# A change to a kernel

A Trainium2 kernel in raw Bass. Each change is traced through the code before it is run; then its result is given, and at the end why.

## The inputs

From the reference program:

~~~python
kernel_name = 'mk_prb_d2_jaxref_r8_a8e5d1'
~~~

The reference program's inputs, by name, type and shape:

~~~text
L0_attn_x: float32 [4, 256, 256]
L0_attn_w_qkv: float32 [256, 6144]
L0_attn_w_gates: float32 [256, 16]
L0_attn_w_out: float32 [2048, 256]
L0_ffn_router_weight: float32 [16, 256]
L0_ffn_e_bias: float32 [16]
L0_ffn_w_up: float32 [16, 256, 128]
L0_ffn_w_down: float32 [16, 128, 256]
L0_ffn_shared_up: float32 [256, 512]
L0_ffn_shared_down: float32 [512, 256]
L1_attn_Wq: float32 [2048, 256]
L1_attn_Wk: float32 [2048, 256]
L1_attn_Wv: float32 [2048, 256]
L1_attn_Wo: float32 [256, 2048]
L1_ffn_router_w: float32 [8, 256]
L1_ffn_gate_w: float32 [8, 704, 256]
L1_ffn_up_w: float32 [8, 704, 256]
L1_ffn_down_w: float32 [8, 256, 704]
~~~

## The kernel

This version passes the check below. Parts that the changes do not touch are left out, as marked.

~~~python
from contextlib import ExitStack
import concourse.bass as bass
from concourse import mybir
F32 = mybir.dt.float32
F32R = mybir.dt.float32r
U32 = mybir.dt.uint32
ALU = mybir.AluOpType
ACT = mybir.ActivationFunctionType
X_AXIS = mybir.AxisListType.X
P = 128
D = 256
KC = D // P
# ... lines 13 to 16 left out
HEADS = 16
PAIRS = HEADS // 2
E0, SHARED, E1 = 16, 4, 8
UNITS = E0 + SHARED
FULL, TAIL = 5, 64
CH = FULL + 1
ROWS = 2 * P
SLOTS = 2 * TOK // ROWS + E1 - 1
ZERO_BLOCKS = 2 * SLOTS // (PAIRS - 2)
JOBS = CH // 2
JOB_COLS = [2 * KC * 2 * P] * (JOBS - 1) + [KC * 2 * P + KC * P]
JOB_AT = [sum(JOB_COLS[:k]) for k in range(JOBS)]
# ... lines 29 to 34 left out
def bass_two_layers(nc, x_d, const_d, alibi_d, qk_d, v_d, o_d, router_d, up_d, down_d, gu_d, down1_d,
                    route_d, sorted_d, outputs_d, out_d):
    with ExitStack() as ctx:
# ... lines 38 to 50 left out
        qk_w = region(0, 2, 2, KC, 2 * P)
        v_w = region(2048, 2, KC, 2 * P)
# ... lines 53 to 64 left out
        router_w = sb("router_w", [P, 2, KC, 32], F32R)
# ... lines 66 to 76 left out
        qk_raw = sb("qk_raw", [P, 2, KC * 2 * P])
        v_raw = sb("v_raw", [P, KC * 2 * P])
# ... lines 79 to 86 left out
        router_raw = sb("router_raw", [P, KC, 32])
# ... lines 88 to 125 left out
        coef = sb("coef", [P, TILES, UNITS])
# ... lines 127 to 138 left out
        proj_bank, score_bank, prt_bank, z_bank = (0, 1), (2, 3), (4, 5), (6, 7)
# ... lines 140 to 147 left out
        gu_loaded, down1_loaded = [sem(f"gu_loaded{k}") for k in range(JOBS)], sem("down1_loaded")
# ... lines 149 to 155 left out
        qk_w_hi, qk_w_split = sem("qk_w_hi"), sem("qk_w_split")
        v_w_hi, v_w_split = sem("v_w_hi"), sem("v_w_split")
# ... lines 158 to 162 left out
        router_hi, router_split = sem("router_hi"), sem("router_split")
# ... lines 164 to 169 left out
        o_done, o_added = sem("o_done"), sem("o_added")
# ... lines 171 to 184 left out
        last_jobs = [(u, 2 * half + i) for half in range(2) for u in (UNITS - 2, UNITS - 1) for i in range(2)]
        block = ctx.enter_context(nc.Block())
        @block.sync
        def _(sp):
# ... lines 189 to 192 left out
            for L in range(2):
                W = 32 if L == 0 else E1
                def load_qk(h, s):
                    sp.dma_start(qk_raw[:, s, :], qk_d[L][h]).then_inc(qk_loaded[s], 16)
                def load_v(p):
                    sp.dma_start(v_raw[:, :], v_d[L][p]).then_inc(v_loaded, 16)
# ... lines 199 to 202 left out
                if L == 1:
                    sp.wait_ge(qk_w_split, HEADS)
                    sp.wait_ge(v_w_split, PAIRS)
                load_qk(0, 0)
                sp.dma_start(router_raw[:, :, 0:W], router_d[L]).then_inc(router_loaded, 16)
                load_v(0)
                load_qk(1, 1)
                if L == 1:
                    sp.wait_ge(o_w_split, PAIRS)
# ... lines 212 to 223 left out
                def next_pair(p, first=False):
                    sp.wait_ge(qk_w_split, 2 * p + (L * HEADS + 1))
                    load_qk(2 * p + 2, 0)
                    sp.wait_ge(v_w_split, p + (L * PAIRS + 1))
                    load_v(p + 1)
                    sp.wait_ge(qk_w_split, 2 * p + (L * HEADS + 2))
                    load_qk(2 * p + 3, 1)
                    if not first:
                        sp.wait_ge(o_w_split, p + L * PAIRS)
# ... lines 233 to 239 left out
                with sp.Fori(1, PAIRS - 1) as p:
# ... lines 241 to 245 left out
                sp.wait_ge(o_w_split, L * PAIRS + PAIRS - 1)
                load_o(PAIRS - 1)
                if L == 0:
                    with sp.Fori(0, UNITS // 2 - 1) as i:
# ... lines 250 to 254 left out
                else:
# ... lines 256 to 265 left out
                    for s in range(2):
                        sp.wait_ge(scores_done, 4 * (2 * HEADS - 1 + s))
# ... lines 268 to 282 left out
        def _(pe):
# ... lines 284 to 300 left out
            def router(L, half):
                W = 32 if L == 0 else E1
                if half == 0:
                    pe.wait_ge(router_split, L + 1)
                for t in range(4 * half, 4 * half + 4):
                    for kc in range(KC):
                        last = product(psum[:, 6, t * W:(t + 1) * W], xn_tile(kc, t),
                                       (router_w[:, 0, kc, 0:W], router_w[:, 1, kc, 0:W]), kc == 0, kc == KC - 1)
                if half == 1:
                    last.then_inc(logits_done, 1)
            def project_qk(L, p, s, before, turning=None, jobs=range(4)):
                head = 2 * p + (L * HEADS + s)
                for j in jobs:
# ... lines 314 to 316 left out
                    if j == 0:
                        pe.wait_ge(qk_w_split, head + 1)
# ... lines 319 to 322 left out
                    for kc in range(KC):
                        w = tuple(qk_w[:, s, i, kc, c * P:(c + 1) * P] for i in range(2))
                        last = product(psum[:, proj_bank[j % 2], :], w, xn_half(kc, half), kc == 0, kc == KC - 1)
                    last.then_inc(qk_done, 1)
            def project_v(L, p):
                pair = p + L * PAIRS
                pe.wait_ge(v_w_split, pair + 1)
                for j in range(4):
# ... lines 331 to 334 left out
                    for i in range(2):
                        t = 2 * j + i
                        for kc in range(KC):
                            w = tuple(v_w[:, k, kc, :] for k in range(2))
# ... lines 339 to 341 left out
            def project_out(L, p, before):
                pair = p + L * PAIRS
                pe.wait_ge(o_w_split, pair + 1)
                pe.wait_ge(z_split, 4 * pair + 4)
                for j in range(4):
                    if j < 2:
                        pe.wait_ge(before[0], before[1] + j)
                    else:
                        pe.wait_ge(o_added, 4 * pair + (j - 1))
# ... lines 351 to 357 left out
            def scores(head, s, b, first):
# ... lines 359 to 362 left out
                bank = psum[:, score_bank[b % 2], :]
# ... lines 364 to 388 left out
            def place_tokens(pair):
# ... lines 390 to 392 left out
                out = psum[:, score_bank[1], :]
# ... lines 394 to 402 left out
            def pair_steps(L, p, first=False, last=False, placing=False):
                pair = p + L * PAIRS
# ... lines 405 to 408 left out
                    for b in (0, 1):
                        attend(2 * pair - 1, pair - 1, 1, b, False)
                for b in (2, 3):
                    scores(2 * pair, 0, b, start)
                if not first:
                    for b in (2, 3):
                        attend(2 * pair - 1, pair - 1, 1, b, False)
                project_v(L, p)
                project_qk(L, p, 1, (v_copied, 4 * pair + 3), (2 * pair, start))
                if placing:
                    place_tokens(pair)
                scores(2 * pair + 1, 1, 0, False)
                if placing:
                    pe.wait_ge(placed_read, 1)
                scores(2 * pair + 1, 1, 1, False)
                if first:
                    pe.wait_ge(logits_copied, L + 1)
                for b in (0, 1):
                    attend(2 * pair, pair, 0, b, start)
                for b in (2, 3):
# ... lines 429 to 442 stand in the diff
                for b in range(SEQS):
                    attend(L * HEADS + HEADS - 1, L * PAIRS + PAIRS - 1, 1, b, False)
            def up(u, s, first):
                pe.wait_ge(up_w_split, u + 1)
                for half in range(2):
                    if not first:
                        pe.wait_ge(relu_done, 2 * u + (half - 3))
                    for kc in range(KC):
                        w = tuple(up_w[:, s, i, kc, :] for i in range(2))
                        last = product(psum[:, up_bank[2 * s + half], :], w, xn_half(kc, half), kc == 0, kc == KC - 1)
                    last.then_inc(up_done, 1)
            def down_two(u, s, j, n, first):
                pe.wait_ge(hid_split, 2 * u + (j // 2 + 1))
                if not first:
                    pe.wait_ge(y_added, n - 3)
                for i in range(2):
                    t = 2 * j + i
                    h = tuple(h0_p[:, s, k, t * P:(t + 1) * P] for k in range(2))
                    last = product(psum[:, down_bank[n % 4 if isinstance(n, int) else j], i * D:(i + 1) * D],
                                   h, (down_w[:, s, 0, :], down_w[:, s, 1, :]), True, True)
# ... lines 463 to 467 left out
            def turn_rows(s, parity, bank):
                pe.wait_ge(xs_loaded[parity], 16 * s + (32 - 16 * parity))
                if isinstance(s, int) and s == 0:
                    pe.wait_ge(scores_read, 8 * HEADS)
                if not (isinstance(s, int) and s < 3):
                    pe.wait_ge(xs_split, s - 1)
                for kc in range(KC):
                    for i in range(2):
                        last = nc.tensor.transpose(psum[:, bank, kc * ROWS + i * P:kc * ROWS + (i + 1) * P],
                                                   xs[:, parity, i, kc * P:(kc + 1) * P], ident)
                last.then_inc(xs_turned, 1)
            def gate_up(s, parity, k):
                n = JOBS * s + k
                bank = 2 * ((JOBS * parity + k) % 2)
                if k == 0:
                    pe.wait_ge(xs_split, s + 1)
                pe.wait_ge(gu_w_split, n + 1)
                if not (isinstance(s, int) and JOBS * s + k < 2):
                    pe.wait_ge(mul_done, n - 1)
                for c in (2 * k, 2 * k + 1):
                    parts_of = 2 if c < FULL else 1
                    for g in range(parts_of):
                        for kc in range(KC):
                            col = c * KC * 2 * P + kc * parts_of * P + g * P
                            last = product(psum[:, up_bank[bank + c % 2], g * ROWS:(g + 1) * ROWS],
                                           (gu_w[:, 0, col:col + P], gu_w[:, 1, col:col + P]),
                                           (xs_t[:, parity, 0, kc, :], xs_t[:, parity, 1, kc, :]),
                                           kc == 0, kc == KC - 1)
                last.then_inc(gu_done, 1)
            def down1(s, parity, weights=down1_w):
                pe.wait_ge(down1_w_split, s + 1)
                pe.wait_ge(hid1_split, JOBS * s + JOBS)
# ... lines 500 to 506 left out
                last.then_inc(down1_done, 1)
            def slot(s, parity):
                gate_up(s, parity, 0)
                turn_rows(s + 1, 1 - parity, 7 - parity)
                gate_up(s, parity, 1)
                down1(s - 1, 1 - parity)
                gate_up(s, parity, 2)
            for L in range(2):
                before = None if L == 0 else (o_added, 4 * PAIRS - 1)
                turn_xn(L, 0)
                pe.wait_ge(xn_split, 4 * L + 2)
                project_qk(L, 0, 0, before, jobs=(0, 1))
                turn_xn(L, 1)
                router(L, 0)
                pe.wait_ge(xn_split, 4 * L + 4)
                project_qk(L, 0, 0, before, jobs=(2, 3))
                router(L, 1)
                pair_steps(L, 0, first=True)
                if L == 1:
                    pair_steps(L, 1, placing=True)
# ... lines 527 to 535 stand in the diff
                    project_out(L, PAIRS - 1, (relu_done, 1))
                    down(0, 0, True)
                    pe.wait_ge(o_added, 4 * PAIRS)
                    up(2, 0, False)
                    down(1, 1, False)
                    with pe.Fori(1, UNITS // 2 - 1) as i:
                        up(2 * i + 1, 1, False)
                        down(2 * i, 0, False)
                        up(2 * i + 2, 0, False)
                        down(2 * i + 1, 1, False)
                    up(UNITS - 1, 1, False)
                    for n, (u, j) in enumerate(last_jobs):
                        if n in (0, 2):
# ... lines 549 to 555 stand in the diff
                    turn_rows(1, 1, 7)
                    pe.wait_ge(o_added, 8 * PAIRS)
                    gate_up(0, 0, 2)
                    pe.wait_ge(pad_zero, 2)
                    slot(1, 1)
                    with pe.Fori(1, (SLOTS - 1) // 2) as i:
                        slot(2 * i, 0)
                        slot(2 * i + 1, 1)
                    for k in range(JOBS):
                        gate_up(SLOTS - 1, 0, k)
                    down1(SLOTS - 2, 1)
                    down1(SLOTS - 1, 0, last_down_w)
        @block.scalar
        def _(act):
            def hi_part(dst, src):
                return nc.scalar.activation(dst, src, ACT.Copy)
            def split_router(L):
                W = 32 if L == 0 else E1
                act.wait_ge(router_loaded, 16 * (L + 1))
                if L == 1:
                    act.wait_ge(logits_done, 1)
                hi_part(router_w[:, 0, :, 0:W], router_raw[:, :, 0:W]).then_inc(router_hi, 1)
            def split_qk(L, p, s, old):
                head = 2 * p + (L * HEADS + s)
                act.wait_ge(qk_loaded[s], 16 * p + 16 * (L * PAIRS + 1))
                if old:
                    act.wait_ge(qk_done, 4 * head - 4)
                hi_part(qk_w[:, s, 0, :, :].rearrange("p a b -> p (a b)"), qk_raw[:, s, :]).then_inc(qk_w_hi, 1)
            def split_v(L, p, old):
                pair = p + L * PAIRS
                act.wait_ge(v_loaded, 16 * pair + 16)
                if old:
                    act.wait_ge(v_done, 4 * pair)
                hi_part(v_w[:, 0, :, :].rearrange("p a b -> p (a b)"), v_raw[:, :]).then_inc(v_w_hi, 1)
            def split_o(L, p, old):
                pair = p + L * PAIRS
# ... lines 592 to 595 left out
            def split_up(u, s, old):
                act.wait_ge(up_loaded[s], 8 * u + (16 - 8 * s))
                if old:
                    act.wait_ge(up_done, 2 * u - 2)
                hi_part(up_w[:, s, 0, :, :].rearrange("p a b -> p (a b)"), up_raw[:, s, :]).then_inc(up_w_hi, 1)
# ... lines 601 to 605 left out
            def split_gu(s, k):
                act.wait_ge(gu_loaded[k], 16 * s + 16)
                if not (isinstance(s, int) and s == 0):
                    act.wait_ge(gu_done, JOBS * s + (k - JOBS + 1))
                cols = slice(JOB_AT[k], JOB_AT[k] + JOB_COLS[k])
                hi_part(gu_w[:, 0, cols], gu_raw[:, cols]).then_inc(gu_w_hi, 1)
            def split_down1(s, weights=down1_w):
                act.wait_ge(down1_loaded, 16 * s + 16)
                if isinstance(s, int) and s == SLOTS - 1:
                    act.wait_ge(gu_done, JOBS * s + 2)
# ... lines 616 to 618 left out
            def take_rows(s, parity, bank):
                act.wait_ge(xs_turned, s + 1)
                hi_part(xs_t[:, parity, 0, :, :].rearrange("p c r -> p (c r)"), psum[:, bank, :]).then_inc(xs_hi, 1)
# ... lines 622 to 625 left out
            def softcap(head):
                for b in range(SEQS):
                    act.wait_ge(scores_done, 4 * head + (b + 1))
                    nc.scalar.activation(sc[:, b, :], psum[:, score_bank[b % 2], 0:3 * P], ACT.Tanh,
                                         scale=SCALE / CAP).then_inc(scores_read, 1)
            def exponentials(L, head, b):
                if L == 0:
                    act.wait_ge(masked, 4 * head + (b + 1))
                else:
                    act.wait_ge(negmax_ready, 4 * (head - HEADS) + (b + 1))
# ... lines 636 to 660 left out
            def pair_steps(L, p, first=False, last=False):
                pair = p + L * PAIRS
                def weights0():
                    if not last:
                        split_qk(L, p + 1, 0, True)
                    if not first:
                        split_o(L, p - 1, not (isinstance(p, int) and p == 1))
                def weights1():
                    if not last:
                        split_qk(L, p + 1, 1, True)
                        split_v(L, p + 1, True)
                if L == 0:
                    softcap(2 * pair)
                if L == 1:
                    weights0()
                exponentials(L, 2 * pair, 0)
                exponentials(L, 2 * pair, 1)
                copy_v(pair, 0)
                exponentials(L, 2 * pair, 2)
                copy_v(pair, 1)
                copy_v(pair, 2)
                exponentials(L, 2 * pair, 3)
                copy_v(pair, 3)
                if L == 0:
# ... lines 685 to 712 stand in the diff
                    for b in range(SEQS):
                        copy_turned(2 * pair + 1, b)
            def hidden_by_half(u, s):
                for half in range(2):
                    n = 2 * u + (half + 1)
                    act.wait_ge(up_done, n)
                    nc.scalar.activation(hid[:, half, :], psum[:, up_bank[2 * s + half], :],
                                         ACT.Relu).then_inc(relu_done, 1)
                    act.wait_ge(relu_done, n)
                    nc.scalar.activation(hid[:, half, :], hid[:, half, :], ACT.Square).then_inc(square_done, 1)
                    act.wait_ge(square_done, n)
                    hi_part(h0_p[:, s, 0, half * HALF:(half + 1) * HALF], hid[:, half, :]).then_inc(hid_hi, 1)
            def hidden(u, s):
                for half in range(2):
                    act.wait_ge(up_done, 2 * u + (half + 1))
                    nc.scalar.activation(hid[:, half, :], psum[:, up_bank[2 * s + half], :],
                                         ACT.Relu).then_inc(relu_done, 1)
                for half in range(2):
                    act.wait_ge(relu_done, 2 * u + (half + 1))
                    nc.scalar.activation(hid[:, half, :], hid[:, half, :], ACT.Square).then_inc(square_done, 1)
# ... lines 733 to 735 left out
            def unit(u, s, up_old, down_old):
                split_up(u + 1, 1 - s, up_old)
# ... lines 738 to 740 left out
            def silu(s, parity, k):
                n, at = JOBS * s + k, (JOBS * parity + k) % 2
                act.wait_ge(gu_done, n + 1)
                if not (isinstance(s, int) and JOBS * s + k < 2):
# ... lines 745 to 747 left out
            def take_hidden(s, parity, k):
                act.wait_ge(mul_done, JOBS * s + (k + 1))
                at = (JOBS * parity + k) % 2
                if k < JOBS - 1:
# ... lines 752 to 762 left out
            def slot(s, parity):
                silu(s, parity, 0)
                take_hidden(s - 1, 1 - parity, 2)
                split_gu(s + 1, 0)
                take_rows(s + 1, 1 - parity, 7 - parity)
                silu(s, parity, 1)
                take_hidden(s, parity, 0)
                split_gu(s + 1, 1)
                take_hidden(s, parity, 1)
                copy_outputs(s - 1, 1 - parity)
                split_down1(s)
                silu(s, parity, 2)
                split_gu(s + 1, 2)
            def last_slot(s):
                silu(s, 0, 0)
                take_hidden(s - 1, 1, 2)
                silu(s, 0, 1)
                take_hidden(s, 0, 0)
                split_down1(s, last_down_w)
                silu(s, 0, 2)
                take_hidden(s, 0, 1)
                take_hidden(s, 0, 2)
                copy_outputs(s - 1, 1)
# ... lines 786 to 797 stand in the diff
                    for kc in range(KC):
                        act.wait_ge(xn_turned, 4 * L + 2 * half + kc + 1)
                        hi_part(xn_t[:, 0, kc, half * HALF:(half + 1) * HALF],
                                psum[:, 2 + 2 * half + kc, :]).then_inc(xn_hi, 1)
                split_v(L, 0, False)
                split_qk(L, 0, 1, False)
                copy_qk(L * HEADS, 0, jobs=(2, 3))
                act.wait_ge(logits_copied, L + 1)
                if L == 0:
                    nc.scalar.activation(sig[:, :, :], logits[:, :, :], ACT.Exp, scale=-1.0).then_inc(logits_exp, 1)
                else:
                    nc.scalar.activation(sig[:, :, 0:E1], logits[:, :, 0:E1], ACT.Exp).then_inc(logits_exp, 1)
                pair_steps(L, 0, first=True)
                with act.Fori(1, PAIRS - 1) as p:
                    pair_steps(L, p)
                pair_steps(L, PAIRS - 1, last=True)
                if L == 0:
                    hidden(0, 0)
                    take_z(end, PAIRS - 1, 1, False)
                    split_down(0, 0, False)
                    unit(1, 1, True, False)
                    with act.Fori(1, UNITS // 2 - 1) as i:
                        unit(2 * i, 0, True, True)
                        unit(2 * i + 1, 1, True, True)
                    unit(UNITS - 2, 0, True, True)
                    split_down(UNITS - 1, 1, True)
                    act.wait_ge(hid_split, 2 * (UNITS - 1))
                    hidden_by_half(UNITS - 1, 1)
                else:
                    silu(0, 0, 0)
                    take_z(end, 2 * PAIRS - 1, 1, False)
                    split_gu(1, 0)
                    silu(0, 0, 1)
                    take_hidden(0, 0, 0)
                    split_gu(1, 1)
                    take_rows(1, 1, 7)
# ... lines 834 to 836 left out
                    split_gu(1, 2)
# ... lines 838 to 843 left out
        def _(pool):
# ... lines 845 to 849 left out
            nc.gpsimd.memset(zeros, 0.0).then_inc(zeros_set, 1)
            pool.wait_ge(const_loaded, 16)
            with pool.Fori(0, HEADS) as head:
                for b in range(SEQS):
                    mask(head, b)
            def lo_part(dst, src, hi):
                return nc.gpsimd.tensor_tensor(dst, src, hi.bitcast(F32), ALU.subtract)
            def split_up(u, s):
                pool.wait_ge(up_w_hi, u + 1)
                lo_part(up_w[:, s, 1, :, :].rearrange("p a b -> p (a b)"), up_raw[:, s, :],
                        up_w[:, s, 0, :, :].rearrange("p a b -> p (a b)")).then_inc(up_w_split, 1)
            def split_down(u, s):
                pool.wait_ge(down_w_hi, u + 1)
                lo_part(down_w[:, s, 1, :], down_raw[:, s, :], down_w[:, s, 0, :]).then_inc(down_w_split, 1)
            split_up(0, 0)
            split_up(1, 1)
            with pool.Fori(0, UNITS // 2 - 1) as i:
                split_down(2 * i, 0)
                split_up(2 * i + 2, 0)
                split_down(2 * i + 1, 1)
# ... lines 870 to 875 stand in the diff
            for t in range(TILES):
                for choice_no in range(2):
                    nc.gpsimd.indirect_dma_start(sorted_d, bass.IndirectOffsetOnAxis(token_row[:, choice_no, t:t + 1], 0),
                                                 xn[1][:, t, :], None).then_inc(sorted_rows, 16)
                    pool.wait_ge(sorted_rows, 32 * t + (16 * choice_no + 16))
            def gather_gu(s):
                for k in range(JOBS):
                    if s > 0:
                        pool.wait_ge(gu_w_split, JOBS * (s - 1) + k + 1)
                    nc.gpsimd.indirect_dma_start(gu_raw[:, JOB_AT[k]:JOB_AT[k] + JOB_COLS[k]], None, gu_d[k],
                                                 bass.IndirectOffsetOnAxis(weight_row[:, s:s + 1], 0)
                                                 ).then_inc(gu_loaded[k], 16)
            def gather_down(s):
                if s > 0:
                    pool.wait_ge(down1_w_split, s)
                nc.gpsimd.indirect_dma_start(down1_raw[:, :], None, down1_d,
                                             bass.IndirectOffsetOnAxis(weight_row[:, s:s + 1], 0)
                                             ).then_inc(down1_loaded, 16)
            gather_gu(0)
            gather_down(0)
            pool.wait_ge(qk_done, 8 * HEADS)
# ... lines 897 to 912 left out
        def _(dve):
# ... lines 914 to 918 left out
            def lo_part(dst, src, hi):
                return nc.vector.tensor_tensor(dst, src, hi.bitcast(F32), ALU.subtract)
            def split_router(L):
                W = 32 if L == 0 else E1
                dve.wait_ge(router_hi, L + 1)
                lo_part(router_w[:, 1, :, 0:W], router_raw[:, :, 0:W], router_w[:, 0, :, 0:W]).then_inc(router_split, 1)
            def split_qk(L, p, s):
                head = 2 * p + (L * HEADS + s)
                dve.wait_ge(qk_w_hi, head + 1)
                lo_part(qk_w[:, s, 1, :, :].rearrange("p a b -> p (a b)"), qk_raw[:, s, :],
                        qk_w[:, s, 0, :, :].rearrange("p a b -> p (a b)")).then_inc(qk_w_split, 1)
            def split_v(L, p):
                dve.wait_ge(v_w_hi, p + (L * PAIRS + 1))
                lo_part(v_w[:, 1, :, :].rearrange("p a b -> p (a b)"), v_raw[:, :],
                        v_w[:, 0, :, :].rearrange("p a b -> p (a b)")).then_inc(v_w_split, 1)
            def split_o(L, p):
                dve.wait_ge(o_w_hi, p + (L * PAIRS + 1))
                lo_part(o_w[:, 1, :, :].rearrange("p a b -> p (a b)"), o_raw[:, :],
                        o_w[:, 0, :, :].rearrange("p a b -> p (a b)")).then_inc(o_w_split, 1)
            def split_gu(s, k):
                dve.wait_ge(gu_w_hi, JOBS * s + (k + 1))
                cols = slice(JOB_AT[k], JOB_AT[k] + JOB_COLS[k])
                lo_part(gu_w[:, 1, cols], gu_raw[:, cols], gu_w[:, 0, cols]).then_inc(gu_w_split, 1)
            def split_down1(s, weights=down1_w):
                dve.wait_ge(down1_w_hi, s + 1)
                lo_part(weights[:, 1, :, :].rearrange("p a b -> p (a b)"), down1_raw[:, :],
                        weights[:, 0, :, :].rearrange("p a b -> p (a b)")).then_inc(down1_w_split, 1)
            def take_rows(s, parity, bank):
                dve.wait_ge(xs_hi, s + 1)
                lo_part(xs_t[:, parity, 1, :, :].rearrange("p c r -> p (c r)"), psum[:, bank, :],
                        xs_t[:, parity, 0, :, :].rearrange("p c r -> p (c r)")).then_inc(xs_split, 1)
            def variances(L, half):
# ... lines 951 to 953 left out
                for t in tiles:
                    if L == 1 and t % 2 == 0:
                        dve.wait_ge(y_added, 4 * (UNITS - 2) + last_jobs.index((UNITS - 1, t // 2)) + 1)
# ... lines 957 to 976 left out
            def split_xn(L, half):
                for kc in range(KC):
                    dve.wait_ge(xn_hi, 4 * L + 2 * half + kc + 1)
                    cols = slice(half * HALF, (half + 1) * HALF)
                    lo_part(xn_t[:, 1, kc, cols], psum[:, 2 + 2 * half + kc, :],
# ... lines 982 to 993 left out
            def router_scores(L):
# ... lines 995 to 998 left out
                if L == 0:
                    nc.vector.memset(coef[:, :, E0:UNITS], 1.0).then_inc(logits_copied, 1)
# ... lines 1001 to 1052 left out
            def read_places():
# ... lines 1054 to 1056 left out
                nc.vector.tensor_copy(position, psum[:, score_bank[1], 0:n])
                nc.vector.tensor_copy(count, psum[:, score_bank[1], n:n + E1]).then_inc(placed_read, 1)
# ... lines 1059 to 1093 left out
            def clip_scores(head, two):
                for b in two:
                    dve.wait_ge(scores_done, 4 * head + (b + 1))
                    nc.vector.tensor_scalar(sc[:, b, :], psum[:, score_bank[b % 2], 0:3 * P], -CLIP / SCALE,
                                            CLIP / SCALE, ALU.max, ALU.min).then_inc(scores_read, 1)
            def bias_and_max(head, b, s):
                own = head - HEADS
# ... lines 1101 to 1118 left out
            def softmax(L, p, s, adding=None):
                head = 2 * p + (L * HEADS + s)
# ... lines 1121 to 1142 left out
            def take_z(head, s):
                for j in range(2):
                    dve.wait_ge(z_hi, 2 * head + (j + 1))
                    cols = slice(j * HALF, (j + 1) * HALF)
                    lo_part(z_p[:, s, 1, cols], psum[:, z_bank[j], :], z_p[:, s, 0, cols]).then_inc(z_split, 1)
            def add_out(pair, j):
                dve.wait_ge(o_done, 4 * pair + (j + 1))
                x2 = x_sb[:, 2 * j:2 * j + 2, :].rearrange("p a b -> p (a b)")
                nc.vector.tensor_tensor(x2, psum[:, proj_bank[j % 2], :], x2, ALU.add).then_inc(o_added, 1)
            def pair_steps(L, p, first=False, last=False, placing=False):
                pair = p + L * PAIRS
                if L == 1:
                    clip_scores(2 * pair, (0, 1))
                    dve.wait_ge(alibi_loaded[0], 16 * p + 16)
                    dve.wait_ge(scores_read, 8 * pair + 2)
                    if not last:
                        split_qk(L, p + 1, 0)
                softmax(L, p, 0)
                if L == 0 and not last:
                    split_qk(L, p + 1, 0)
                if not first:
                    split_o(L, p - 1)
                if L == 0 and first:
                    choose0_groups()
                if L == 0 and last:
# ... lines 1168 to 1173 stand in the diff
                    read_places()
                if L == 1:
                    clip_scores(2 * pair + 1, (0, 1))
                    dve.wait_ge(alibi_loaded[1], 16 * p + 16)
                    dve.wait_ge(scores_read, 8 * pair + 6)
                    if not last:
                        split_qk(L, p + 1, 1)
                softmax(L, p, 1, adding=None if first else pair - 1)
                if not last:
                    if L == 0:
                        split_qk(L, p + 1, 1)
                    split_v(L, p + 1)
                if L == 0 and first:
                    choose0_rank(0)
# ... lines 1188 to 1202 stand in the diff
                for half in halves:
                    dve.wait_ge(hid_hi, 2 * u + (half + 1))
                    cols = slice(half * HALF, (half + 1) * HALF)
                    lo_part(h0_p[:, s, 1, cols], hid[:, half, :], h0_p[:, s, 0, cols]).then_inc(hid_split, 1)
            def add_two(u, j, n):
                dve.wait_ge(down_done, n + 1)
                if isinstance(n, int) and n < 4:
                    dve.wait_ge(o_added, 4 * (PAIRS - 1) + j + 1)
                elif isinstance(n, int) and n >= 4 * (UNITS - 2):
                    dve.wait_ge(y_added, n - 1)
                else:
                    dve.wait_ge(y_added, n - 3)
                for i in range(2):
                    t = 2 * j + i
                    last = nc.vector.scalar_tensor_tensor(
                        out=x_sb[:, t, :], in0=psum[:, down_bank[n % 4 if isinstance(n, int) else j], i * D:(i + 1) * D],
                        scalar=coef[:, t, bass.ds(u, 1)], in1=x_sb[:, t, :], op0=ALU.mult, op1=ALU.add)
                last.then_inc(y_added, 1)
            def add_unit(u):
                for j in range(4):
                    add_two(u, j, 4 * u + j)
# ... lines 1224 to 1226 left out
            def multiply(s, parity, k):
                n, at = JOBS * s + k, (JOBS * parity + k) % 2
                dve.wait_ge(silu_done, n + 1)
                if not (isinstance(s, int) and JOBS * s + k < 2):
                    dve.wait_ge(hid1_split, n - 1)
                if k < JOBS - 1:
# ... lines 1233 to 1240 left out
            def take_hidden(s, parity, k):
                dve.wait_ge(hid1_hi, JOBS * s + (k + 1))
                at = (JOBS * parity + k) % 2
                if k < JOBS - 1:
                    last = lo_part(h1_p[:, parity, 1, 2 * k:2 * k + 2, :], hid1[:, at, :, :],
                                   h1_p[:, parity, 0, 2 * k:2 * k + 2, :])
                else:
                    lo_part(h1_p[:, parity, 1, 2 * k, :], hid1[:, at, 0, :], h1_p[:, parity, 0, 2 * k, :])
                    last = lo_part(h1_p[0:TAIL, parity, 1, FULL, :], hid1[0:TAIL, at, 1, :],
                                   h1_p[0:TAIL, parity, 0, FULL, :])
                last.then_inc(hid1_split, 1)
            def slot(s, parity):
                multiply(s, parity, 0)
                take_hidden(s - 1, 1 - parity, 2)
                split_gu(s + 1, 0)
                take_rows(s + 1, 1 - parity, 7 - parity)
                multiply(s, parity, 1)
                take_hidden(s, parity, 0)
                split_gu(s + 1, 1)
                take_hidden(s, parity, 1)
                split_down1(s)
                multiply(s, parity, 2)
                split_gu(s + 1, 2)
            def last_slot(s):
                multiply(s, 0, 0)
                take_hidden(s - 1, 1, 2)
                multiply(s, 0, 1)
                take_hidden(s, 0, 0)
                split_down1(s, last_down_w)
                take_hidden(s, 0, 1)
                multiply(s, 0, 2)
                take_hidden(s, 0, 2)
            def add_choice(choice_no, t):
                dve.wait_ge(y_loaded[choice_no][t], 16)
                if choice_no == 0:
                    dve.wait_ge(final, t + 1)
                nc.vector.scalar_tensor_tensor(out=x_sb[:, t, :], in0=y_back[:, t, choice_no, :],
                                               scalar=weight[:, choice_no, t:t + 1], in1=x_sb[:, t, :],
                                               op0=ALU.mult, op1=ALU.add).then_inc(final, 1)
            for L in range(2):
                variances(L, 0)
                normalise_x(L, 0)
# ... lines 1283 to 1289 stand in the diff
                    variances(L, 1)
                else:
                    variances(L, 1)
# ... lines 1293 to 1302 stand in the diff
                    pair_steps(L, 1, placing=True)
                with dve.Fori(1 + L, PAIRS - 1) as p:
                    pair_steps(L, p)
                pair_steps(L, PAIRS - 1, last=True)
                end = L * HEADS + HEADS - 1
                def add_last_out():
                    for j in range(4):
                        add_out(L * PAIRS + PAIRS - 1, j)
                if L == 0:
                    hidden_lo(0, 0)
                    take_z(end, 1)
                    add_last_out()
                    unit(1, 1)
                    with dve.Fori(1, UNITS // 2 - 1) as i:
                        unit(2 * i, 0)
                        unit(2 * i + 1, 1)
                    unit(UNITS - 2, 0)
                    for n in range(4):
                        if n < 2:
                            hidden_lo(UNITS - 1, 1, halves=(n,))
                        add_two(*last_jobs[n], 4 * (UNITS - 2) + n)
                else:
                    multiply(0, 0, 0)
                    take_z(end, 1)
# ... lines 1327 to 1334 stand in the diff
                    split_down1(0)
                    split_gu(1, 2)
                    slot(1, 1)
                    with dve.Fori(1, (SLOTS - 1) // 2) as i:
                        slot(2 * i, 0)
                        slot(2 * i + 1, 1)
                    last_slot(SLOTS - 1)
                    dve.wait_ge(o_added, 8 * PAIRS)
                    for choice_no in (1, 0):
                        for t in range(TILES):
                            add_choice(choice_no, t)
def kernel(L0_attn_x, L0_attn_w_qkv, L0_attn_w_gates, L0_attn_w_out, L0_ffn_router_weight, L0_ffn_e_bias,
           L0_ffn_w_up, L0_ffn_w_down, L0_ffn_shared_up, L0_ffn_shared_down, L1_attn_Wq, L1_attn_Wk, L1_attn_Wv,
           L1_attn_Wo, L1_ffn_router_w, L1_ffn_gate_w, L1_ffn_up_w, L1_ffn_down_w):
    import numpy as np
    import concourse.bacc as bacc
    from concourse.bass_utils import run_bass_kernel_spmd
    def a(v):
        return np.asarray(v)
    def chunks(w):
        return w.reshape(KC, P, -1).transpose(1, 0, 2)
    def attention_weights(wq, wk, wv, wo):
        q, k = (chunks(w).reshape(P, KC, HEADS, P).transpose(2, 0, 1, 3) for w in (wq, wk))
        qk = np.concatenate([q, k], axis=3).reshape(HEADS, P, KC * 2 * P)
        v = chunks(wv).reshape(P, KC, PAIRS, 2 * P).transpose(2, 0, 1, 3).reshape(PAIRS, P, KC * 2 * P)
        o = wo.reshape(PAIRS, 2, P, D).transpose(0, 2, 1, 3).reshape(PAIRS, P, 2 * D)
        return qk, v, o
    HD = HEADS * P
# ... lines 1363 to 1368 left out
    ups = ups.reshape(UNITS, KC, P, P).transpose(0, 2, 1, 3).reshape(UNITS, P, KC * P)
# ... lines 1370 to 1390 left out
    start = 2.0 ** (-8.0 / HEADS)
    slopes = np.array([start * start ** i for i in range(HEADS)], np.float32).astype(np.float64)
# ... lines 1393 to 1408 left out
    gu_d = [give(f"w_gate_up1_{k}", gu[:, JOB_AT[k]:JOB_AT[k] + JOB_COLS[k]]) for k in range(JOBS)]
# ... lines 1410 to 1417 left out
~~~

## The check

Each version is built for the chip and then run in the instruction-level simulator with its race detector on. The run must end, and the outputs must be finite and agree with the reference within bounds. A version can fail by a data race, a semaphore race, a deadlock, NaN or inf, wrong values, a read of memory that it has not written, or a refusal by the build. The simulator fills memory that was never written with NaN and refuses most reads of bytes that still belong to an earlier tile.

## Change 1, to the kernel above

~~~diff
--- before.py
+++ after.py
@@ -429,14 +429,19 @@
                     scores(2 * pair + 1, 1, b, False)
                 for b in (2, 3):
                     attend(2 * pair, pair, 0, b, start)
+                if L == 1 and last:
+                    turn_rows(0, 0, score_bank[0])
                 if not first:
                     project_out(L, p - 1, (qk_copied, 8 * pair + 7))
                 if not last:
                     project_qk(L, p + 1, 0, (qk_copied, 8 * pair + 7) if first else (o_added, 4 * pair - 1),
                                (2 * pair + 1, False))
                 else:
-                    if L == 1:
-                        turn_rows(0, 0, score_bank[0])
+                    pe.wait_ge(o_added, 4 * pair)
+                    if L == 0:
+                        up(0, 0, True)
+                    else:
+                        gate_up(0, 0, 0)
                     for b in range(SEQS):
                         turn_probs(2 * pair + 1, False, b)
             def attend_last(L):
@@ -527,9 +532,7 @@
                 with pe.Fori(1 + L, PAIRS - 1) as p:
                     pair_steps(L, p)
                 pair_steps(L, PAIRS - 1, last=True)
-                pe.wait_ge(o_added, 4 * (L * PAIRS + PAIRS - 1))
-                if L == 0:
-                    up(0, 0, True)
+                if L == 0:
                     attend_last(L)
                     pe.wait_ge(scores_read, 4 * HEADS)
                     up(1, 1, True)
@@ -549,7 +552,6 @@
                             pe.wait_ge(down_w_split, u + 1)
                         down_two(u, u % 2, j, 4 * (UNITS - 2) + n, False)
                 else:
-                    gate_up(0, 0, 0)
                     attend_last(L)
                     gate_up(0, 0, 1)
                     project_out(L, PAIRS - 1, (mul_done, 1))
@@ -685,28 +687,28 @@
                     weights0()
                 if L == 1 and last:
                     split_gu(0, 0)
+                    split_gu(0, 1)
                 if not first:
                     take_z(2 * pair - 1, pair - 1, 1, False)
                 copy_qk(2 * pair + 1, 1, turning=2 * pair)
                 if L == 0:
                     softcap(2 * pair + 1)
+                if L == 0 and last:
+                    split_up(0, 0, False)
+                    split_up(1, 1, False)
                 if L == 1:
                     weights1()
                 for b in range(SEQS):
                     exponentials(L, 2 * pair + 1, b)
                 if L == 0:
                     weights1()
-                if L == 0 and last:
-                    split_up(0, 0, False)
-                    split_up(1, 1, False)
                 if L == 1 and last:
-                    for k in range(1, JOBS):
-                        split_gu(0, k)
+                    take_rows(0, 0, score_bank[0])
                 take_z(2 * pair, pair, 0, not first)
                 if last:
                     split_o(L, p, True)
                 if L == 1 and last:
-                    take_rows(0, 0, score_bank[0])
+                    split_gu(0, 2)
                 if not last:
                     copy_qk(2 * pair + 2, 0, turning=2 * pair + 1)
                 else:
@@ -786,12 +788,15 @@
                 copy_outputs(s, 0)
             for L in range(2):
                 end = L * HEADS + HEADS - 1
+                if L == 1:
+                    split_qk(L, 0, 0, False)
                 for half in range(2):
                     act.wait_ge(var_ready, 2 * L + half + 1)
                     tiles = slice(4 * half, 4 * half + 4)
                     nc.scalar.activation(std[:, tiles], var_eps[:, tiles], ACT.Sqrt).then_inc(std_ready, 1)
                     if half == 0:
-                        split_qk(L, 0, 0, False)
+                        if L == 0:
+                            split_qk(L, 0, 0, False)
                     else:
                         split_router(L)
                         copy_qk(L * HEADS, 0, jobs=(0, 1))
@@ -870,6 +875,17 @@
                 split_up(2 * i + 3, 1)
             split_down(UNITS - 2, 0)
             split_down(UNITS - 1, 1)
+            for s in range(2):
+                pool.wait_ge(qk_w_hi, HEADS + s + 1)
+                lo_part(qk_w[:, s, 1, :, :].rearrange("p a b -> p (a b)"), qk_raw[:, s, :],
+                        qk_w[:, s, 0, :, :].rearrange("p a b -> p (a b)")).then_inc(qk_w_split, 1)
+                if s == 0:
+                    pool.wait_ge(router_hi, 2)
+                    lo_part(router_w[:, 1, :, 0:E1], router_raw[:, :, 0:E1],
+                            router_w[:, 0, :, 0:E1]).then_inc(router_split, 1)
+                    pool.wait_ge(v_w_hi, PAIRS + 1)
+                    lo_part(v_w[:, 1, :, :].rearrange("p a b -> p (a b)"), v_raw[:, :],
+                            v_w[:, 0, :, :].rearrange("p a b -> p (a b)")).then_inc(v_w_split, 1)
             pool.wait_ge(rows_ready, 1)
             pool.wait_ge(zeros_stored, 16 * 2 * (SLOTS + 1))
             pool.wait_ge(xn_ready, 2 * TILES)
@@ -1168,6 +1184,7 @@
                     choose0_rank(4)
                 if L == 1 and last:
                     split_gu(0, 0)
+                    split_gu(0, 1)
                 if not first:
                     take_z(2 * pair - 1, 1)
                 if placing:
@@ -1188,15 +1205,14 @@
                 if L == 1 and first:
                     choose1()
                 if L == 1 and last:
-                    for k in range(1, JOBS):
-                        split_gu(0, k)
+                    take_rows(0, 0, score_bank[0])
                 take_z(2 * pair, 0)
                 if placing:
                     choose_rows()
                 if last:
                     split_o(L, p)
                 if L == 1 and last:
-                    take_rows(0, 0, score_bank[0])
+                    split_gu(0, 2)
                 if L == 0 and last:
                     choose0_weights()
             def hidden_lo(u, s, halves=(0, 1)):
@@ -1283,7 +1299,6 @@
                 if L == 1:
                     for n in range(4, 6):
                         add_two(*last_jobs[n], 4 * (UNITS - 2) + n)
-                    split_qk(L, 0, 0)
                     split_xn(L, 0)
                     for n in range(6, 8):
                         add_two(*last_jobs[n], 4 * (UNITS - 2) + n)
@@ -1293,10 +1308,12 @@
                     split_qk(L, 0, 0)
                     split_xn(L, 0)
                 normalise_x(L, 1)
-                split_router(L)
+                if L == 0:
+                    split_router(L)
                 split_xn(L, 1)
-                split_v(L, 0)
-                split_qk(L, 0, 1)
+                if L == 0:
+                    split_v(L, 0)
+                    split_qk(L, 0, 1)
                 router_scores(L)
                 pair_steps(L, 0, first=True)
                 if L == 1:
@@ -1327,8 +1344,8 @@
                     split_gu(1, 0)
                     multiply(0, 0, 1)
                     take_hidden(0, 0, 0)
+                    add_last_out()
                     split_gu(1, 1)
-                    add_last_out()
                     take_rows(1, 1, 7)
                     multiply(0, 0, 2)
                     take_hidden(0, 0, 1)
~~~

### Trace

1. The diff, in order.
- PE `pair_steps`: `turn_rows(0, 0, score_bank[0])` (bank 2) moves ahead of `project_out`. In the last pair, `o_added >= 4 * pair` and then `up(0, 0, True)` or `gate_up(0, 0, 0)` move ahead of `turn_probs`.
- PE main: the old wait, `up` and `gate_up(0, 0, 0)` are removed.
- ACT `pair_steps`: `split_gu(0, 1)`, both `split_up` and `take_rows(0, ...)` move earlier, and `split_gu(0, 2)` follows `split_o`.
- ACT main: the layer 1 `split_qk(1, 0, 0)` precedes the `var_ready` wait.
- Pool: new low parts for head 16, the layer 1 router, v of pair 8, and head 17. They increment `qk_w_split`, `router_split` and `v_w_split`.
- DVE `pair_steps`: `split_gu` and `take_rows` move as on ACT.
- DVE main: the four layer 1 first splits are removed, and `add_last_out` moves one place ahead of `split_gu(1, 1)`.

2. `turn_rows(0, 0, 2)`. Does bank 2 still hold scores? The function waits `scores_read, 8 * HEADS` = 128 = 4*32, so every score block has been read. Its rows need `xs_loaded[0] >= 32`, which does not depend on PE's later work. `project_out` uses banks 0 and 1. The bank is then read by `take_rows`, first on ACT and then on DVE behind `xs_hi >= 1`. `xs_hi` follows `xs_turned`, and ACT and DVE reach it in the same place in their orders. That access closes.

3. The last pair on PE. `o_added >= 4 * pair` asks for 28 in layer 0 and 60 in layer 1. `project_out(L, 6)` is issued just before, and DVE adds it in `softmax(L, p, 1, adding=pair - 1)`. That softmax works on scores issued earlier on PE. The placement of the adds is in left-out lines 1121 to 1142, so the position inside the softmax is not visible. Nothing printed makes the softmax need `turn_probs`.
`gate_up(0, 0, 0)` waits `xs_split >= 1` and `gu_w_split >= 1`. DVE does `split_gu(0, 0)` and then `take_rows` after the softmax, before `take_z(2 * pair, 0)`. ACT does likewise after its exponentials. No printed wait there needs `turn_probs`, so no cycle appears.
`up(0, 0, True)` waits `up_w_split >= 1` from Pool, which follows `up_w_hi` from ACT. ACT now issues that before the exponentials. It closes.

4. `split_gu(0, 1)` now comes before `copy_qk` of head 31. Does `gu_w` share bytes with `qk_w` slot 1? The layout of `gu_w` is in left-out lines 53 to 64, so this cannot be decided from the printed text.
The semaphore order still matches on both engines: jobs 0, 1, 2 give `gu_w_hi` and `gu_w_split` 1, 2, 3.

5. ACT's early `split_qk(1, 0, 0, False)`. Its load waits on SP for `qk_w_split >= HEADS`, so the layer 0 splits have finished. It waits `qk_loaded[0] >= 144`. The slot 0 weights of head 14 were read long before, since ACT has passed the units behind `up_done`, which PE issues after them. It closes.

6. Pool operands. `qk_raw`, `qk_w`, `router_*` and `v_*` are SBUF tensors, and the subtract is the form Pool already runs. No PSUM operand is involved. `router_split` 2 and `router_hi` 2 pair up. Pool's first step waits `qk_w_hi >= 17`, issued by ACT without needing Pool's later scatters. No deadlock.

7. Each changed semaphore now has two incrementing engines. For `v_w_split`, DVE makes 1 to 8, Pool makes 9, and DVE makes 10 onward. The load for pair 9 is issued after SP's `v_w_split >= p + (L * PAIRS + 1)` = 9, so DVE's 10 follows Pool's 9. For `router_split`, DVE's 1 precedes Pool's 2 through `router_hi >= 2`, for which ACT waits `logits_done`, and PE's router waited for 1.

8. `qk_w_split`: DVE makes 1 to 16, Pool makes 17 (head 16) and 18 (head 17), and DVE resumes with head 18. Pool's 17 follows DVE's 16, because SP waits for 16 before loading head 16. Does DVE's increment for head 18 follow Pool's for head 17?
- SP `next_pair(0)` in layer 1: `sp.wait_ge(qk_w_split, 17)`, then `load_qk(2, 0)`. Head 16's increment is enough.
- ACT `split_qk(1, 1, 0, True)`: waits `qk_loaded[0] >= 160` and `qk_done >= 4*18 - 4 = 68`, which is heads 0 to 16. Its own high part of head 17 came earlier, but that is the high part only.
- DVE `pair_steps(1, 0)`: `clip_scores(16, (0, 1))`, the alibi, `scores_read >= 66`, then `split_qk(1, 1, 0)` behind `qk_w_hi >= 19`. The first two score blocks of head 16 come from head 16's projection, while PE's `project_qk(L, p, 1, ...)` with its wait of 18 follows the scores for b = 2, 3.
- `router_scores` depends on Pool's router low part, but Pool issues v and head 17 after that one. So it orders neither.

9. The removed DVE line `split_qk(L, 0, 1)` gave this order by DVE's program order. No printed wait replaces it. Two increments, Pool's for head 17 and DVE's for head 18, are unordered when the count is 17.

10. Who waits there? PE for head 17: `pe.wait_ge(qk_w_split, head + 1)` = 18. The value 18 can come from DVE's head 18 while Pool is still writing `qk_w[:, 1, 1]`. SP's `sp.wait_ge(qk_w_split, 2 * p + (L * HEADS + 2))` = 18 is the same, and it lets `load_qk(3, 1)` overwrite `qk_raw[:, 1]` while Pool reads it. Left-out lines 212 to 223 and 233 to 239 on SP could hold further waits, but none of the printed ones reaches head 17's low part. The Trainium skill describes the engines as parallel streams joined only through semaphores, so Pool's usual earliness is no order.

11. The rest. On DVE, `add_last_out` before `split_gu(1, 1)` waits `o_done` of `project_out(L, PAIRS - 1, (mul_done, 1))`. PE issues this after `gate_up(0, 0, 1)`, which needs only job 1 of slot 0, and `multiply(0, 0, 0)` has run. `split_o` and both z parts precede it. No cycle.

12. Weighing. The printed code shows one fault: the 18 of `qk_w_split` can be met by different increments, from Pool and from DVE. The data races on `qk_w` and `qk_raw` slot 1 are its consequence and would be met after the wait itself. The unseen `gu_w` layout is a weaker suspicion and lies later in the run. The forecast is a semaphore race at the start of layer 1.

Verdict before the run: it fails with a semaphore race (chance of passing: 13 in 100).

### Result

The version failed with a semaphore race.

~~~text
SemaphoreRace: DVE (I-6034) increments semaphore 151:qk_w_split from 18 to 19 and is not ordered after SP (I-200)'s wait for it >= 18, which can be met by Pool (I-4818) (incremented it to 18) and also by this update: on hardware the wait may pass after either.
~~~

## Trying a fix

Steps 8 to 10 found this fault: DVE's increment of `qk_w_split` from 18 to 19 is head 18's, and Pool's to 18 is head 17's. DVE must wait for 18 before `pair_steps(1, 0)`; one wait there protects both SP's and PE's waits for 18.

~~~diff
--- before.py
+++ after.py
@@ -1316,4 +1316,6 @@
                     split_qk(L, 0, 1)
                 router_scores(L)
+                if L == 1:
+                    dve.wait_ge(qk_w_split, HEADS + 2)
                 pair_steps(L, 0, first=True)
                 if L == 1:
~~~

DVE's 19 now follows Pool's 17 and 18, the increments that a wait for 18 counts. Pool's v increment precedes its 18, so `v_w_split` 10 is ordered too. Pool needs only high parts that ACT issues without DVE's `pair_steps(1, 0)`, so no cycle appears. The main risk is hidden: `split_gu(0, 1)` now precedes `copy_qk` of head 31, and the bytes of `gu_w` are in left-out lines. Chance of passing: 72 in 100.

The patched version passed the check.

The pass confirms that the wait leaves no race on `qk_w_split` and closes no cycle; the patched version was not run on a chip. The patch cures the fault and keeps Pool's share. The wait stands earlier than it must: it is ahead of head 16's `clip_scores`, while only `split_qk(L, p + 1, 0)` needs it. The feared clash over `gu_w`, a guess at left-out lines, raised no fault in this run.

## Why change 1 failed

An increment that a wait did not count is safe when it is ordered after the wait, or after the increments that the wait counted. The message shows an update ordered after neither. Before the change, DVE's program order supplied the second.

A chip could be harmed (not run): if Pool is late, SP's `load_qk(2 * p + 3, 1)` may overwrite `qk_raw` slot 1 under Pool's read, and PE may read an unfinished `qk_w` slot 1.

The trace in hindsight. The forecast was right. Step 8 decided it: its counts for ACT's `split_qk(1, 1, 0, True)` recount to 160 and 68, and DVE's score wait to 66, and none reaches head 17's low part. Steps 9 and 10 hold as well and named SP's wait for 18.

Step 11 is incomplete: `project_out` also waits `mul_done` 2 at j = 1, and `multiply(0, 0, 1)` precedes `add_last_out` on DVE.

Steps 3, 4 and 10 rested partly on left-out lines: the place of the adds in softmax, the layout of `gu_w`, and SP's further waits. The message settles the last for SP's wait. Step 3 also passed over a wait: in layer 1, `turn_rows` with its `scores_read` wait for 128 now stands ahead of `project_out`, so the adds in the softmax must not come before DVE's last score reads, and those lines are left out. The patched version keeps the early `split_gu(0, 1)` and the new PE order, and the simulator found no fault there.

To carry over. When part of a counted series moves to another engine, check at each hand-over that the next engine's increment is ordered after the last one of the old engine, or after every wait for that value, and not merely after the value before it.
